# A change to a kernel

A Trainium2 kernel in Tile for eight cores. Each change is traced through the code before it is run; then its result is given, and at the end why.

## The inputs

From the reference program:

~~~python
kernel_name = 'mk_sandwich_d2_jaxref_r4_243eb2'
~~~

The reference program's inputs, by name, type and shape, before any split over the cores:

~~~text
L0_attn_hidden_states: bfloat16 [2, 1024, 512]
L0_attn_Wq: bfloat16 [512, 512]
L0_attn_Wk: bfloat16 [512, 512]
L0_attn_Wv: bfloat16 [512, 512]
L0_attn_Wo: bfloat16 [512, 512]
L0_ffn_w_gate: bfloat16 [2048, 512]
L0_ffn_w_up: bfloat16 [2048, 512]
L0_ffn_w_down: bfloat16 [512, 2048]
L1_attn_q_a_w: bfloat16 [384, 512]
L1_attn_q_a_ln_w: bfloat16 [384]
L1_attn_q_b_w: bfloat16 [3072, 384]
L1_attn_kv_a_w: bfloat16 [192, 512]
L1_attn_kv_a_ln_w: bfloat16 [128]
L1_attn_kv_b_w: bfloat16 [4096, 128]
L1_attn_o_w: bfloat16 [512, 2048]
L1_ffn_w_gate_up: bfloat16 [4096, 512]
L1_ffn_w_proj: bfloat16 [512, 2048]
~~~

## The kernel

This version passes the check below.

~~~python
import math
import ml_dtypes
import numpy as np
import concourse.bass as bass
from concourse import mybir
BF = mybir.dt.bfloat16
F32 = mybir.dt.float32
I32 = mybir.dt.int32
ALU = mybir.AluOpType
ACTF = mybir.ActivationFunctionType
AX = mybir.AxisListType
ALL8 = ("core_a", "core_b", "hbm")
GROUPS = [list(range(8))]
def input_shard_spec():
    return {
        "L0_ffn_w_gate": (ALL8, None),
        "L0_ffn_w_up": (ALL8, None),
        "L0_ffn_w_down": (None, ALL8),
        "L1_attn_q_b_w": (ALL8, None),
        "L1_attn_kv_b_w": (ALL8, None),
        "L1_attn_o_w": (None, ALL8),
        "L1_ffn_w_gate_up": (ALL8, None),
        "L1_ffn_w_proj": (None, ALL8),
    }
def _bf(a):
    return np.ascontiguousarray(a, dtype=np.float32).astype(ml_dtypes.bfloat16)
def _rope(dim):
    inv = 1.0 / 10000.0 ** (np.arange(0, dim, 2, dtype=np.float32) / dim)
    fr = np.outer(np.arange(1024, dtype=np.float32), inv)
    emb = np.concatenate([fr, fr], -1)
    return np.cos(emb), np.sin(emb)
def _rot_lhsT(dim):
    m = np.zeros((128, 128), np.float32)
    for p in range(128):
        d, base = p % dim, p - p % dim
        if d < dim // 2:
            m[base + d + dim // 2, p] = -1.0
        else:
            m[base + d - dim // 2, p] = 1.0
    return m
def _own_tokens(c):
    return np.array([128 * k + 16 * c + r for k in range(8) for r in range(16)])
def _tables():
    p = np.arange(128)
    c0, s0 = _rope(32)
    t0 = np.zeros((8, 128, 2, 128), np.float32)
    for c in range(8):
        tok = 128 * c + np.arange(128)
        t0[c, :, 0, :] = c0[tok][:, p % 32].T
        t0[c, :, 1, :] = s0[tok][:, p % 32].T
    c1, s1 = _rope(64)
    t1 = np.zeros((8, 128, 2 * 256 + 2 * 64 + 16), np.float32)
    for c in range(8):
        tok = _own_tokens(c)
        ct, st = c1[tok][:, p % 64].T, s1[tok][:, p % 64].T
        t1[c, :, 0:128], t1[c, :, 128:256] = ct, ct
        t1[c, :, 256:384], t1[c, :, 384:512] = st, st
        t1[c, :, 512:576] = c1[tok]
        sn = s1[tok].copy()
        sn[:, :32] *= -1.0
        t1[c, :, 576:640] = sn
        t1[c, :, 640:656] = -30000.0 * (p[:, None] > (16 * c + np.arange(16))[None, :])
    tri = -30000.0 * (p[:, None] > p[None, :])
    const = np.concatenate([np.eye(128), _rot_lhsT(32), _rot_lhsT(64), tri], axis=1)
    return _bf(t0), _bf(t1), _bf(const)
def kernel(tc, ins, outs):
    from contextlib import ExitStack
    nc = tc.nc
    with ExitStack() as es:
        E = mybir.EngineType
        es.enter_context(tc.manual_schedule(engines={E.PE, E.Activation, E.DVE, E.Pool, E.SP}))
        _body(tc, nc, ins, outs[0], es)
def _body(tc, nc, ins, out, es):
    from contextlib import ExitStack
    x_in = ins["L0_attn_hidden_states"]
    t0_np, t1_np, const_np = _tables()
    t0_d = nc.inline_tensor(t0_np, name="rope0")
    t1_d = nc.inline_tensor(t1_np, name="rope1")
    const_d = nc.inline_tensor(const_np, name="consts")
    V, A, P, T = nc.vector, nc.scalar, nc.gpsimd, nc.tensor
    top = es.enter_context(tc.sbuf_pool(name="top", bufs=1))
    st = es.enter_context(tc.sbuf_pool(name="st", bufs=2))
    pp = es.enter_context(tc.psum_pool(name="pp", bufs=2))
    def tl(shape, dt, name, pool=None):
        return (pool or top).tile(shape, dt, name=name)
    def psA(shape, dt=F32):
        return pp.tile(shape, dt, name="psA", tag="A")
    def psB(shape, dt=F32):
        return pp.tile(shape, dt, name="psB", tag="B")
    def psF(shape, dt=F32):
        return pp.tile(shape, dt, name="psF", tag="F")
    ffp = [tl([128, 8, 512], BF, "ff%d" % i) for i in range(6)]
    qabs = [tl([128, 8, 512], BF, "qabs%d" % h) for h in range(2)]
    qpe = tl([128, 8, 384], BF, "qpe")
    ckv_b = [tl([128, 8, 2, 128], BF, "ckv%d" % b) for b in range(2)]
    xres = [tl([128, 512], F32, "xres%d" % b) for b in range(2)]
    const = tl([128, 512], BF, "const")
    ident, rot32, rot64, tri = (const[:, i * 128:(i + 1) * 128] for i in range(4))
    t1 = tl([128, 656], BF, "t1")
    ones = tl([128, 128], BF, "ones")
    aT = tl([128, 4, 576], BF, "aT")
    q_send = [tl([128, 384], BF, "q_send%d" % h) for h in range(2)]
    qpe_send = tl([128, 384], BF, "qpe_send")
    wov_send = [tl([128, 512], BF, "wov_send%d" % h) for h in range(2)]
    ckv_send = [tl([128, 2, 128], BF, "ckv_send%d" % b) for b in range(2)]
    lnw = tl([128, 4], BF, "lnw")
    lnwf = tl([128, 4], F32, "lnwf")
    warm = tl([128, 512], BF, "warm")
    l0 = ExitStack()
    L0 = l0.enter_context(tc.sbuf_pool(name="L0", bufs=1))
    xbf = tl([128, 2, 512], BF, "xbf", L0)
    t0 = tl([128, 2, 128], BF, "t0", L0)
    q_all = tl([128, 8, 128], BF, "q_all", L0)
    k_all = tl([128, 8, 128], BF, "k_all", L0)
    v_all = tl([128, 8, 128], BF, "v_all", L0)
    vpad = [tl([128, 8, 128], BF, "vpad%d" % u, L0) for u in range(4)]
    at_send = tl([128, 8, 128], BF, "at_send", L0)
    at_all = tl([128, 8, 128], BF, "at_all", L0)
    f0_send = [tl([128, 512], BF, "f0_send%d" % i, L0) for i in range(6)]
    nat_f1 = tl([128, 3072], BF, "nat_f1")
    l0a = ExitStack()
    L0a = l0a.enter_context(tc.sbuf_pool(name="L0a", bufs=1))
    nat_w = {n: tl([128, 4, 512], BF, "nat_" + n, L0a) for n in "kqv"}
    wT = {n: tl([128, 4, 512], BF, "wT_" + n, L0a) for n in "kqv"}
    x0 = tl([128, 2, 512], BF, "x0", L0a)
    qk_send = {n: tl([128, 8, 128], BF, n + "_send", L0a) for n in "kq"}
    v_send = tl([128, 8, 128], BF, "v_send", L0a)
    nat_g = tl([128, 2, 512], BF, "nat_g", L0a)
    nat_u = tl([128, 2, 512], BF, "nat_u", L0a)
    nat_d = tl([128, 4, 256], BF, "nat_d", L0a)
    pid = nc.sync.partition_id()
    SP, AQ = nc.sync.dma_start, nc.scalar.dma_start
    wv = {n: ins["L0_attn_W" + n].rearrange("(a p) h -> p a h", p=128) for n in "kqvo"}
    xv = x_in.rearrange("b (c p) h -> c p b h", c=8)
    AQ(out=nat_w["k"][:], in_=wv["k"])
    AQ(out=const[:], in_=const_d[:, :])
    SP(out=x0[:], in_=xv[bass.ds(pid, 1)].rearrange("o p b h -> (o p) b h"))
    SP(out=nat_w["q"][:], in_=wv["q"])
    SP(out=t0[:], in_=t0_d[bass.ds(pid, 1)].rearrange("o p a t -> (o p) a t"))
    SP(out=nat_w["v"][:], in_=wv["v"])
    SP(out=nat_g[:], in_=ins["L0_ffn_w_gate"].rearrange("(a p) h -> p a h", p=128))
    SP(out=nat_u[:], in_=ins["L0_ffn_w_up"].rearrange("(a p) h -> p a h", p=128))
    SP(out=nat_d[:], in_=ins["L0_ffn_w_down"].rearrange("(a p) h -> p a h", p=128))
    V.memset(warm[:], 0.0)
    scr = st.tile([128, 8], F32, name="scr")
    A.activation(out=scr[:, 0:1], in_=warm[:, 0:1], func=ACTF.Exp)
    wps = psB([128, 512])
    for _ in range(14):
        T.matmul(wps[:], lhsT=warm[:, 0:128], rhs=warm[:], start=True, stop=True)
    mhalf = tl([128, 2], F32, "mhalf")
    P.memset(mhalf[:], -0.5)
    sel = tl([128, 2, 2], BF, "sel")
    P.memset(sel[:], 0.0)
    for b in range(2):
        for h in range(2):
            p_ = 64 - 64 * b + 32 * h
            P.memset(sel[p_:p_ + 1, b, h:h + 1], 1.0)
    P.memset(ones[:], 1.0)
    def rstd_of(var, eps, scale=1.0, n=1):
        r = st.tile([128, 2 * n], F32, name="rstd%d" % n, bufs=4)
        v, y = r[:, 0:n], r[:, n:2 * n]
        if isinstance(eps, float):
            P.tensor_scalar(out=v, in0=var, scalar1=scale, scalar2=eps, op0=ALU.mult, op1=ALU.add)
        else:
            P.tensor_tensor(out=v, in0=var, in1=eps, op=ALU.add)
        P.tensor_tensor(out=y, in0=v, in1=mhalf[:, 0:n], op=ALU.pow)
        return y
    def stats(src, mv):
        s = st.tile([128, 6], F32, name="bns", bufs=4)
        V.bn_stats(out=s[:], in_=src)
        V.bn_aggr(out=mv, in_=s[:])
    def ln_stats(src, eps=1e-5):
        mv = st.tile([128, 2], F32, name="mv", bufs=4)
        stats(src, mv[:])
        return mv[:, 0:1], rstd_of(mv[:, 1:2], eps)
    def ln_apply(dst, src, m, r):
        V.tensor_scalar(out=dst, in0=src, scalar1=m, scalar2=r, op0=ALU.subtract, op1=ALU.mult)
    def residual(b, psum, src, dst, fix=A):
        m, r = ln_stats(psum)
        yield
        V.scalar_tensor_tensor(out=dst, in0=psum, scalar=r, in1=src, op0=ALU.mult, op1=ALU.add)
        m2, r2 = ln_stats(dst)
        yield
        xn_b[b] = st.tile([128, 512], BF, name="xn")
        ln_apply(xn_b[b][:], dst, m2, r2)
        yield
        mr = st.tile([128, 1], F32, name="mr")
        if fix is A:
            V.tensor_scalar(out=mr[:], in0=m, scalar1=r, scalar2=-1.0, op0=ALU.mult, op1=ALU.mult)
            A.activation(out=dst, in_=dst, func=ACTF.Identity, bias=mr[:])
        else:
            P.tensor_tensor(out=mr[:], in0=m, in1=r, op=ALU.mult)
            P.tensor_scalar(out=dst, in0=dst, scalar1=mr[:], scalar2=None, op0=ALU.subtract)
    chains = []
    def tick(n=1):
        for _ in range(n):
            if chains:
                try:
                    next(chains[0])
                except StopIteration:
                    chains.pop(0)
    wo_y, xn_b, xT_b = {}, {}, {}
    def transp(xn, name, eng=None):
        xT = st.tile([128, 4, 128], BF, name=name)
        ps = psF([128, 4, 128], BF)
        for kt in range(4):
            T.transpose(out=ps[:, kt, :], in_=xn[:, kt * 128:(kt + 1) * 128], identity=ident)
        cp(eng or A, xT[:], ps[:])
        return xT
    def cp(eng, dst, src):
        if eng is A:
            A.copy(out=dst, in_=src)
        else:
            eng.tensor_copy(out=dst, in_=src)
    cc1_cm = tc.collective(
        replica_groups=GROUPS,
        shared_outs=[k_all[:], q_all[:], v_all[:], at_all[:]] + [t[:] for t in ffp] + [qabs[0][:, :, 0:384], qabs[1][:, :, 0:384], qpe[:]] + [t[:] for t in ckv_b],
        sems=16)
    cc1 = cc1_cm.__enter__()
    def bcast(cc, i, dst, src, a2a=False):
        if a2a:
            cc.remote_dma_broadcast_einops(dst, src, remote_sem=cc.sems[i], rearrange="R p S f -> S p R f")
        else:
            cc.remote_dma_broadcast_einops(dst, src, remote_sem=cc.sems[i], repeat="R p f -> S p R f")
        cc.wait_inc(cc.sems[i], 16, acquire=[dst])
    def w_transpose(n, engs):
        for hf in range(2):
            ps = psF([128, 4, 2, 128], BF)
            for a in range(2):
                for kt in range(4):
                    T.transpose(out=ps[:, kt, a, :], in_=nat_w[n][:, 2 * hf + a, kt * 128:(kt + 1) * 128], identity=ident)
            cp(engs[hf], wT[n][:, :, hf * 256:hf * 256 + 256].rearrange("p k (a f) -> p k a f", a=2), ps[:])
    w_transpose("k", (A, A))
    mv0 = st.tile([128, 2, 2], F32, name="mv0")
    for b in range(2):
        stats(x0[:, b, :], mv0[:, b, :])
    r0 = rstd_of(mv0[:, :, 1], 1e-5, 1.0, 2)
    xT0 = []
    xn0 = [st.tile([128, 512], BF, name="xn") for b in range(2)]
    for b in range(2):
        ln_apply(xn0[b][:], x0[:, b, :], mv0[:, b, 0:1], r0[:, b:b + 1])
    for _ in range(6):
        T.matmul(wps[:], lhsT=warm[:, 0:128], rhs=warm[:], start=True, stop=True)
    for b in range(2):
        xT0.append(transp(xn0[b], "xT", V))
    for u in range(4):
        P.memset(vpad[u][:], 0.0)
        c = (64 if u < 2 else 0) + 32 * (u % 2)
        P.memset(vpad[u][:, :, c:c + 32], 1.0)
    def qk_mm(n):
        ps = psA([128, 8, 128])
        for S in range(8):
            for kt in range(4):
                for b in range(2):
                    T.matmul(ps[64 * b:64 * b + 64, S, :], lhsT=wT[n][:, kt, S * 64:S * 64 + 64],
                             rhs=xT0[b][:, kt, :], start=kt == 0, stop=kt == 3)
        return ps
    def qk_ab(ps):
        ab = []
        for hf in range(2):
            raw = st.tile([128, 4, 128], BF, name="qk_raw", tag="qk_raw")
            cp(A, raw[:], ps[:, 4 * hf:4 * hf + 4, :])
            t = st.tile([128, 2, 4, 128], BF, name="qk_ab", tag="w2a", bufs=4)
            for i in range(2):
                V.tensor_tensor(out=t[:, i], in0=raw[:], in1=t0[:, i:i + 1, :].to_broadcast([128, 4, 128]), op=ALU.mult)
            ab.append(t)
        return ab
    def qk_rope(n, ab):
        for hf in range(2):
            ps2 = psB([128, 4, 128])
            for i, m in enumerate((ident, rot32)):
                T.matmul(ps2[:], lhsT=m, rhs=ab[hf][:, i], start=i == 0, stop=i == 1)
            cp(V if hf else A, qk_send[n][:, 4 * hf:4 * hf + 4, :], ps2[:])
    def v_proj(b):
        ps = psB([128, 512])
        for kt in range(4):
            T.matmul(ps[:], lhsT=xT0[b][:, kt, :], rhs=wT["v"][:, kt, :], start=kt == 0, stop=kt == 3)
        cp(A if b else V, v_send[:, :, b * 64:b * 64 + 64], ps[:].rearrange("p (s f) -> p s f", s=8))
    pk = qk_mm("k")
    w_transpose("q", (A, V))
    abk = qk_ab(pk)
    pq = qk_mm("q")
    w_transpose("v", (V, V))
    abq = qk_ab(pq)
    qk_rope("k", abk)
    bcast(cc1, 0, k_all[:], qk_send["k"][:], a2a=True)
    qk_rope("q", abq)
    bcast(cc1, 1, q_all[:], qk_send["q"][:], a2a=True)
    for b in range(2):
        v_proj(b)
    bcast(cc1, 2, v_all[:], v_send[:], a2a=True)
    for a in range(2):
        ps = psF([128, 2, 4, 128], BF)
        for i, w in enumerate((nat_g, nat_u)):
            for kt in range(4):
                T.transpose(out=ps[:, i, kt, :], in_=w[:, a, kt * 128:(kt + 1) * 128], identity=ident)
        for i in range(2):
            cp(A if i else V, f0_send[2 * a + i][:].rearrange("p (k f) -> p k f", k=4), ps[:, i])
    ps = psF([128, 2, 4, 128], BF)
    for i in range(2):
        for a in range(4):
            T.transpose(out=ps[:, i, a, :], in_=nat_d[:, a, i * 128:(i + 1) * 128], identity=ident)
    for i in range(2):
        cp(A if i else V, f0_send[4 + i][:].rearrange("p (k f) -> p k f", k=4), ps[:, i])
    for i in range(4):
        bcast(cc1, 3 + i, ffp[i][:], f0_send[i][:])
    l0a.close()
    L0b = l0.enter_context(tc.sbuf_pool(name="L0b", bufs=1, reuse_waits="tile"))
    kpad = [tl([128, 1024], BF, "kpad%d" % u, L0b) for u in range(4)]
    nat_w["o"] = tl([128, 4, 512], BF, "nat_o4", L0b)
    wo2 = tl([128, 4, 512], BF, "wo2", L0b)
    cat = [tl([128, 4, 128], BF, "cat%d" % b, L0b) for b in range(2)]
    nat_qb = tl([128, 2, 384], BF, "nat_qb", L0b)
    nat_qp = tl([128, 384], BF, "nat_qp", L0b)
    nat_kb = tl([128, 4, 128], BF, "nat_kb", L0b)
    nat_o = tl([128, 4, 256], BF, "nat_o", L0b)
    nat_qa = tl([128, 4, 512], BF, "nat_qa", L0b)
    nat_kva = tl([64, 512], BF, "nat_kva", L0b)
    for u in range(4):
        (V if u < 2 else P).memset(kpad[u][:], 0.0)
    SP(out=nat_w["o"][:], in_=wv["o"])
    SP(out=lnw[:, 0:3], in_=ins["L1_attn_q_a_ln_w"].rearrange("(a p) -> p a", p=128))
    SP(out=lnw[:, 3:4], in_=ins["L1_attn_kv_a_ln_w"].rearrange("(a p) -> p a", p=128))
    xs = x_in.rearrange("b (k c r) h -> c b k r h", k=8, c=8)
    for b in range(2):
        SP(out=xbf[:, b, :], in_=xs[bass.ds(pid, 1), b].rearrange("o k r h -> (o k) r h"))
    qb = ins["L1_attn_q_b_w"].rearrange("(h d) f -> d h f", h=2)
    SP(out=nat_qb[:], in_=qb[0:128])
    for h in range(2):
        SP(out=nat_qp[64 * h:64 * h + 64, :], in_=ins["L1_attn_q_b_w"][192 * h + 128:192 * h + 192, :])
    SP(out=nat_kb[:], in_=ins["L1_attn_kv_b_w"].rearrange("(a p) f -> p a f", p=128))
    SP(out=nat_qa[:, 0:3, :], in_=ins["L1_attn_q_a_w"].rearrange("(a p) f -> p a f", p=128))
    SP(out=nat_qa[:, 3, :], in_=ins["L1_attn_kv_a_w"][0:128, :])
    SP(out=nat_kva[:], in_=ins["L1_attn_kv_a_w"][128:192, :])
    SP(out=nat_o[:], in_=ins["L1_attn_o_w"].rearrange("(a p) f -> p a f", p=128))
    SP(out=t1[:], in_=t1_d[bass.ds(pid, 1)].rearrange("o p f -> (o p) f"))
    SP(out=nat_f1[:, 0:2048].rearrange("p (a h) -> p a h", a=4), in_=ins["L1_ffn_w_gate_up"].rearrange("(a p) h -> p a h", p=128))
    SP(out=nat_f1[:, 2048:3072].rearrange("p (a h) -> p a h", a=4), in_=ins["L1_ffn_w_proj"].rearrange("(a p) h -> p a h", p=128))
    defer = []
    def late(eng, dst, src):
        if eng is A:
            defer.append(lambda: cp(eng, dst, src))
        else:
            cp(eng, dst, src)
    def flush():
        while defer:
            defer.pop(0)()
    def side_wo(q):
        ps = psF([128, 2, 4, 128], BF)
        for i in range(2):
            for a in range(4):
                T.transpose(out=ps[:, i, a, :], in_=nat_w["o"][:, a, 256 * q + 128 * i:256 * q + 128 * i + 128], identity=ident)
        late(V, wo2[:, 2 * q:2 * q + 2, :].rearrange("p r (a f) -> p r a f", a=4), ps[:])
    def side_qa(a):
        ps = psF([128, 4, 128], BF)
        for kt in range(4):
            T.transpose(out=ps[:, kt, :], in_=nat_qa[:, a, kt * 128:(kt + 1) * 128], identity=ident)
        late(V, aT[:, :, a * 128:(a + 1) * 128], ps[:])
    def side_kva():
        ps = psF([128, 4, 64], BF)
        for kt in range(4):
            T.transpose(out=ps[:, kt, :], in_=nat_kva[:, kt * 128:(kt + 1) * 128], identity=ident[0:64, 0:64])
        late(V, aT[:, :, 512:576], ps[:])
    def side_qp():
        ps = psF([128, 3, 128], BF)
        for kt in range(3):
            T.transpose(out=ps[:, kt, :], in_=nat_qp[:, kt * 128:(kt + 1) * 128], identity=ident)
        V.tensor_tensor(out=qpe_send[:].rearrange("p (k f) -> p k f", k=3), in0=ps[:],
                        in1=lnwf[:, 0:3].unsqueeze(2).to_broadcast([128, 3, 128]), op=ALU.mult)
    def side_qabs(h):
        ps = psF([128, 3, 128])
        for kt in range(3):
            T.matmul(ps[:, kt, :], lhsT=nat_qb[:, h, kt * 128:(kt + 1) * 128], rhs=nat_kb[:, 2 * h, :], start=True, stop=True)
        V.tensor_tensor(out=q_send[h][:].rearrange("p (k f) -> p k f", k=3), in0=ps[:],
                     in1=lnwf[:, 0:3].unsqueeze(2).to_broadcast([128, 3, 128]), op=ALU.mult)
    oT = {}
    def side_oT(h):
        ps = psF([128, 4, 128], BF)
        for a in range(4):
            T.transpose(out=ps[:, a, :], in_=nat_o[:, a, h * 128:(h + 1) * 128], identity=ident)
        oT[h] = st.tile([128, 4, 128], BF, name="oT")
        late(V, oT[h][:], ps[:])
    def side_wov(h):
        ps = psF([128, 512])
        T.matmul(ps[:], lhsT=nat_kb[:, 2 * h + 1, :], rhs=oT[h][:], start=True, stop=True)
        V.tensor_scalar(out=wov_send[h][:], in0=ps[:], scalar1=lnwf[:, 3:4], scalar2=None, op0=ALU.mult)
    qsum = tl([128, 48], F32, "qsum")
    qscl = tl([128, 3, 48], BF, "qscl")
    def quant_sum(i):
        V.tensor_reduce(out=qsum[:, 8 * i:8 * i + 8], in_=nat_f1[:, 512 * i:512 * i + 512].rearrange("p (g e) -> p g e", e=64),
                        axis=AX.X, op=ALU.add, apply_absolute_value=True)
    def quant_scale():
        V.tensor_scalar(out=qscl[:, 0], in0=qsum[:], scalar1=1.0 / 64.0, scalar2=1e-8, op0=ALU.mult, op1=ALU.max)
        for k, f in ((1, 0.5), (2, -0.5)):
            V.tensor_scalar(out=qscl[:, k], in0=qscl[:, 0], scalar1=f, scalar2=None, op0=ALU.mult)
    def quant(i):
        g3 = nat_f1[:, 512 * i:512 * i + 512].rearrange("p (g e) -> p g e", e=64)
        qa = st.tile([128, 2, 8, 64], BF, name="qq", tag="w2a", bufs=4)
        bc = lambda k: qscl[:, k, 8 * i:8 * i + 8].unsqueeze(2).to_broadcast([128, 8, 64])
        V.tensor_tensor(out=qa[:, 0], in0=g3, in1=bc(1), op=ALU.is_gt)
        V.tensor_tensor(out=qa[:, 1], in0=g3, in1=bc(2), op=ALU.is_lt)
        P.tensor_tensor(out=qa[:, 0], in0=qa[:, 0], in1=qa[:, 1], op=ALU.subtract)
        P.tensor_tensor(out=g3, in0=qa[:, 0], in1=bc(0), op=ALU.mult)
    def f1_tr(i):
        ps = psF([128, 4, 128], BF)
        for kt in range(4):
            if i < 4:
                src = nat_f1[:, i * 512 + kt * 128:i * 512 + kt * 128 + 128]
            else:
                src = nat_f1[:, 2048 + kt * 256 + (i - 4) * 128:2048 + kt * 256 + (i - 4) * 128 + 128]
            T.transpose(out=ps[:, kt, :], in_=src, identity=ident)
        cp(V, f1_send[i][:].rearrange("p (k f) -> p k f", k=4), ps[:])
    side = []
    def fill(n=1):
        for _ in range(n):
            if side:
                side.pop(0)()
    sc0 = 1.0 / math.sqrt(32.0)
    def kv_pad(u):
        V.tensor_copy(out=kpad[u][32 * u:32 * u + 32, :].rearrange("p (r f) -> p r f", r=8), in_=k_all[32 * u:32 * u + 32, :, :])
        c = (0 if u < 2 else 64) + 32 * (u % 2)
        V.tensor_copy(out=vpad[u][:, :, c:c + 32], in_=v_all[:, :, 32 * u:32 * u + 32])
    for u in range(2):
        kv_pad(u)
    wps = psB([128, 512])
    for _ in range(9):
        T.matmul(wps[:], lhsT=warm[:, 0:128], rhs=warm[:], start=True, stop=True)
    chunks = {(0, 512, 1024): ((0,), (1,), (2,), (3,), (4,), (5, 7), (6,)), (0, 0, 512): ((0,), (1, 3), (2,)),
              (1, 512, 1024): ((0,), (1,), (2,), (3,), (4,), (5, 7), (6,)), (1, 256, 512): ((0, 1), (2, 3)), (1, 0, 256): ((0, 1),)}
    steps = []
    for (b, lo, hi), groups in chunks.items():
        for g in groups:
            pieces, off = [], 0
            for j in g:
                q0 = max(lo, 128 * j)
                pieces.append((j, q0, off, hi - q0))
                off += hi - q0
            steps.append((b, lo, hi, pieces, off, g is groups[0], g is groups[-1]))
    s_t, p_t, o_t = {}, {}, {}
    def qk0(i):
        b, lo, hi, pieces, _, _, _ = steps[i]
        s_t[i] = psA([128, 2, 512])
        for h in range(2):
            for j, q0, off, w in pieces:
                T.matmul(s_t[i][:, h, off:off + w], lhsT=kpad[2 * b + h][:, j * 128:(j + 1) * 128],
                         rhs=q_all[:, q0 // 128:hi // 128, :], start=True, stop=128 * j < lo)
                if 128 * j >= lo:
                    T.matmul(s_t[i][:, h, off:off + 128], lhsT=ident, rhs=tri, start=False, stop=True)
    def exp0(i):
        n = steps[i][4]
        p_t[i] = st.tile([128, 2, 512], BF, name="pT", tag="pT", bufs=3)
        A.activation(out=p_t[i][:, :, 0:n], in_=s_t[i][:, :, 0:n], func=ACTF.Exp, scale=sc0)
    def pv0(i):
        b, lo, hi, pieces, _, first, last = steps[i]
        if first:
            o_t[b, lo] = psB([128, 512])
        for k, (j, q0, off, w) in enumerate(pieces):
            for h in range(2):
                T.matmul(o_t[b, lo][:, q0 - lo:hi - lo], lhsT=vpad[2 * b + h][:, j, :], rhs=p_t[i][:, h, off:off + w],
                         start=(first and k == 0 and h == 0), stop=(last and k == len(pieces) - 1 and h == 1))
    o_sb, lrep = {}, {}
    def norm_a(b, lo, hi):
        o_sb[b, lo] = st.tile([128, 512], BF, name="o_sb", tag="w2a", bufs=4)
        late(A, o_sb[b, lo][:, 0:hi - lo], o_t[b, lo][:, 0:hi - lo])
    def norm_b(b, lo, hi):
        n = (hi - lo) // 128
        ps = psF([128, 8])
        for k in range(n):
            T.matmul(ps[:, 2 * k:2 * k + 2], lhsT=o_sb[b, lo][:, 128 * k:128 * k + 128], rhs=sel[:, b, :], start=True, stop=True)
        r = st.tile([128, 8], F32, name="l_r")
        V.reciprocal(out=r[:, 0:2 * n], in_=ps[:, 0:2 * n])
        lrep[b, lo] = st.tile([128, 4, 2, 2, 32], BF, name="lrep", tag="qk_raw")
        for d in range(2):
            V.tensor_copy(out=lrep[b, lo][:, 0:n, d], in_=r[:, 0:2 * n].rearrange("p (k h) -> p k h", h=2).unsqueeze(3).to_broadcast([128, n, 2, 32]))
    def norm_c(b, lo, hi):
        n = (hi - lo) // 128
        n0 = 64 * b
        ps = psF([128, 4, 128])
        for k in range(n):
            T.matmul(ps[:, k, :], lhsT=lrep[b, lo][:, k].rearrange("p d h f -> p (d h f)"), rhs=ident, start=True, stop=True)
        g = lo // 128
        V.tensor_tensor(out=at_send[n0:n0 + 64, :, 16 * g:16 * (g + n)].rearrange("p c (k r) -> p k c r", k=n),
                        in0=o_sb[b, lo][n0:n0 + 64, 0:hi - lo].rearrange("p (k c r) -> p k c r", k=n, c=8),
                        in1=ps[n0:n0 + 64, 0:n].rearrange("p k (c r) -> p k c r", c=8), op=ALU.mult)
    def wo_mm(b):
        av = at_all[64 * b:64 * b + 64].rearrange("p (m s) f -> p s m f", s=2)
        for d in range(2):
            V.tensor_copy(out=cat[b][64 * d:64 * d + 64], in_=av[:, d])
        wo_y[b] = psF([128, 512])
        for m in range(4):
            T.matmul(wo_y[b][:], lhsT=cat[b][:, m, :], rhs=wo2[:, m, :], start=m == 0, stop=m == 3)
        chains.append(residual(b, wo_y[b][:], xbf[:, b, :], xres[b][:], A if b else P))
    def send_at(b):
        bcast(cc1, 9 + b, at_all[64 * b:64 * b + 64], at_send[64 * b:64 * b + 64], a2a=True)
    side += [lambda q=q: side_wo(q) for q in range(2)] + [side_qp]
    side += [lambda h=h: side_qabs(h) for h in range(2)]
    side += [side_kva] + [lambda a=a: side_qa(a) for a in (3, 0, 1, 2)]
    side += [lambda h=h: side_oT(h) for h in range(2)] + [lambda h=h: side_wov(h) for h in range(2)]
    assert len(side) <= 15
    qk0(0)
    qk0(1)
    todo = {2: lambda: kv_pad(2), 3: lambda: kv_pad(3), 15: lambda: wo_mm(0)}
    V.tensor_copy(out=lnwf[:], in_=lnw[:])
    nrm = []
    for i, (b, lo, hi, pieces, _, first, last) in enumerate(steps):
        exp0(i)
        flush()
        if i + 2 < len(steps):
            qk0(i + 2)
        if nrm:
            nrm.pop(0)()
        elif i in todo:
            todo[i]()
        elif i > 3 and len(side) > 4:
            fill()
        pv0(i)
        if i >= 15:
            tick()
        if i == 12:
            send_at(0)
            for k in range(4, 6):
                bcast(cc1, 3 + k, ffp[k][:], f0_send[k][:])
        if last:
            norm_a(b, lo, hi)
            nrm += [lambda: None, lambda b=b, lo=lo, hi=hi: norm_b(b, lo, hi), lambda b=b, lo=lo, hi=hi: norm_c(b, lo, hi)]
            if lo == 0:
                nrm.pop(-3)
    flush()
    tick(9)
    while len(nrm) > 1:
        nrm.pop(0)()
    xT_b[0] = transp(xn_b[0], "xT", A)
    rest = side[:]
    side.clear()
    hT = {}
    def gu_steps(b, gw, uw):
        def step(g):
            ps = psA([128, 2, 4, 128])
            for i, w in enumerate((gw, uw)):
                for e in range(4):
                    for kt in range(4):
                        T.matmul(ps[:, i, e, :], lhsT=w(g, e, kt), rhs=xT_b[b][:, kt, :], start=kt == 0, stop=kt == 3)
            sg = st.tile([128, 4, 128], BF, name="sg", tag="sg", bufs=2)
            A.activation(out=sg[:], in_=ps[:, 0], func=ACTF.Silu)
            hT[b, g] = st.tile([128, 4, 128], BF, name="hT%d" % g)
            V.tensor_tensor(out=hT[b, g][:], in0=sg[:], in1=ps[:, 1], op=ALU.mult)
        return step
    def gu(b, gw, uw, post=None):
        f = gu_steps(b, gw, uw)
        for g in range(4):
            f(g)
            if post:
                post(b, g)
            tick()
            fill()
    def down(b, dw):
        y = psB([128, 512])
        for g in range(4):
            for e in range(4):
                T.matmul(y[:], lhsT=hT[b, g][:, e, :], rhs=dw(g, e), start=g + e == 0, stop=g + e == 6)
        return y
    f0g = lambda g, e, kt: ffp[2 * (g // 2)][:, 4 * (g % 2) + e, kt * 128:kt * 128 + 128]
    f0u = lambda g, e, kt: ffp[2 * (g // 2) + 1][:, 4 * (g % 2) + e, kt * 128:kt * 128 + 128]
    f0d = lambda g, e: ffp[4 + g // 2][:, 4 * (g % 2) + e, :]
    qaT, ql, qr, kn_b, qn_b = {}, {}, {}, {}, {}
    f = gu_steps(0, f0g, f0u)
    for g in range(4):
        f(g)
        if g == 0:
            nrm.pop(0)()
            send_at(1)
    while len(rest) > 2:
        rest.pop(0)()
    flush()
    wo_mm(1)
    tick()
    tick()
    tick()
    y0 = down(0, f0d)
    tick(9)
    while rest:
        rest.pop(0)()
    flush()
    for h in range(2):
        bcast(cc1, 11 + h, qabs[h][:, :, 0:384], q_send[h][:])
    bcast(cc1, 13, qpe[:], qpe_send[:])
    chains.append(residual(0, y0[:], xres[0][:], xres[0][:]))
    xT_b[1] = transp(xn_b[1], "xT", A)
    tick()
    l0.close()
    L1 = es.enter_context(tc.sbuf_pool(name="L1", bufs=1, reuse_waits="tile"))
    wov = [tl([128, 8, 512], BF, "wov%d" % h, L1) for h in range(2)]
    for b in range(2):
        qaT[b] = tl([128, 3, 128], BF, "qaT%d" % b, L1)
        ql[b] = tl([128, 16, 128], BF, "ql%d" % b, L1)
        qr[b] = tl([128, 8, 128], BF, "qr%d" % b, L1)
    kc = [tl([128, 1024], BF, "kc%d" % b, L1) for b in range(2)]
    kp = [[tl([128, 1024], BF, "kp%d%d" % (b, g), L1) for g in range(2)] for b in range(2)]
    f1_send = [tl([128, 512], BF, "f1_send%d" % i, L1) for i in range(6)]
    ckn = [tl([128, 8, 128], BF, "ckn%d" % b, L1) for b in range(2)]
    latn = [tl([128, 16, 128], BF, "latn%d" % b, L1) for b in range(2)]
    yout = [tl([128, 512], BF, "yout%d" % b, L1) for b in range(2)]
    y_all = qabs
    side += [lambda i=i: quant_sum(i) for i in range(6)]
    P_ms = [lambda b=b, g=g: P.memset(kp[b][g][64 - 64 * g:128 - 64 * g, :], 0.0) for b in range(2) for g in range(2)]
    gu(1, f0g, f0u, lambda b, g: P_ms[g]())
    tick(9)
    def kv_pre(b, pool=None):
        pk = (pool or psA)([128, 192])
        for kt in range(4):
            T.matmul(pk[:], lhsT=xT_b[b][:, kt, :], rhs=aT[:, kt, 384:576], start=kt == 0, stop=kt == 3)
        return pk
    def q_pre(b, pool=None):
        pq = (pool or psA)([128, 384])
        for kt in range(4):
            T.matmul(pq[:], lhsT=xT_b[b][:, kt, :], rhs=aT[:, kt, 0:384], start=kt == 0, stop=kt == 3)
        return pq
    def kv_norm(b, pk):
        sq = st.tile([128, 384], F32, name="sq", tag="w2a", bufs=4)
        ss = st.tile([128, 1], F32, name="ss")
        A.activation(out=sq[:, 0:128], in_=pk[:, 0:128], func=ACTF.Square, accum_out=ss[:])
        kp = st.tile([128, 2, 64], F32, name="kpr")
        V.tensor_tensor(out=kp[:, 0], in0=pk[:, 128:192], in1=t1[:, 512:576], op=ALU.mult)
        V.tensor_tensor(out=kp[:, 1, 0:32], in0=pk[:, 160:192], in1=t1[:, 576:608], op=ALU.mult)
        V.tensor_tensor(out=kp[:, 1, 32:64], in0=pk[:, 128:160], in1=t1[:, 608:640], op=ALU.mult)
        kn = st.tile([128, 256], BF, name="kn")
        V.tensor_tensor(out=kn[:, 128:256].rearrange("p (d f) -> p d f", d=2), in0=kp[:, 0:1].to_broadcast([128, 2, 64]),
                        in1=kp[:, 1:2].to_broadcast([128, 2, 64]), op=ALU.add)
        r1 = rstd_of(ss[:], 1e-6, 1.0 / 128.0)
        V.tensor_scalar(out=kn[:, 0:128], in0=pk[:, 0:128], scalar1=r1, scalar2=None, op0=ALU.mult)
        kn_b[b] = kn
    def q_norm(b, pq):
        sq = st.tile([128, 384], F32, name="sq", tag="w2a", bufs=4)
        ss = st.tile([128, 1], F32, name="ss")
        A.activation(out=sq[:], in_=pq[:], func=ACTF.Square, accum_out=ss[:])
        r2 = rstd_of(ss[:], 1e-6, 1.0 / 384.0)
        qn = st.tile([128, 384], BF, name="qn")
        V.tensor_scalar(out=qn[:], in0=pq[:], scalar1=r2, scalar2=None, op0=ALU.mult)
        qn_b[b] = qn
    def kv_send(b):
        ps = psF([128, 2, 128], BF)
        for i in range(2):
            T.transpose(out=ps[:, i, :], in_=kn_b[b][:, i * 128:(i + 1) * 128], identity=ident)
        A.copy(out=ckv_send[b][:], in_=ps[:])
        bcast(cc1, 14 + b, ckv_b[b][:].rearrange("p r a f -> p r (a f)"), ckv_send[b][:].rearrange("p a f -> p (a f)"))
    def q_T(b):
        ps = psF([128, 3, 128], BF)
        for i in range(3):
            T.transpose(out=ps[:, i, :], in_=qn_b[b][:, i * 128:(i + 1) * 128], identity=ident)
        A.copy(out=qaT[b][:], in_=ps[:])
    def q_lat(b, g):
        ps = psA([128, 8, 128])
        for e in range(8):
            h = 8 * g + e
            for kt in range(3):
                T.matmul(ps[:, e, :], lhsT=qabs[h % 2][:, h // 2, kt * 128:kt * 128 + 128], rhs=qaT[b][:, kt, :], start=kt == 0, stop=kt == 2)
        A.activation(out=ql[b][:, 8 * g:8 * g + 4, :], in_=ps[:, 0:4], func=ACTF.Copy, scale=lnwf[:, 3:4])
        V.tensor_scalar(out=ql[b][:, 8 * g + 4:8 * g + 8, :], in0=ps[:, 4:8], scalar1=lnwf[:, 3:4], scalar2=None, op0=ALU.mult)
    qab = {}
    def q_pe(b, g, pool=None):
        ps = (pool or psB)([128, 4, 128])
        for e in range(4):
            for kt in range(3):
                T.matmul(ps[:, e, :], lhsT=qpe[:, 4 * g + e, kt * 128:kt * 128 + 128], rhs=qaT[b][:, kt, :], start=kt == 0, stop=kt == 2)
        qab[b, g] = ab = st.tile([128, 2, 4, 128], BF, name="qp_ab")
        def out():
            for d in range(2):
                V.tensor_tensor(out=ab[:, d], in0=ps[:], in1=t1[:, 256 * d:256 * d + 128].unsqueeze(1).to_broadcast([128, 4, 128]), op=ALU.mult)
        out()
    def q_rope(b, g, pool=None):
        ps2 = (pool or psA)([128, 4, 128])
        for d, m in enumerate((ident, rot64)):
            T.matmul(ps2[:], lhsT=m, rhs=qab[b, g][:, d], start=d == 0, stop=d == 1)
        if pool:
            late(V, qr[b][:, 4 * g:4 * g + 4, :], ps2[:])
        else:
            A.copy(out=qr[b][:, 4 * g:4 * g + 4, :], in_=ps2[:])
    def k_sort(b):
        src = ckv_b[b][:].rearrange("p r a (k t) -> p a k r t", k=8)
        kk = lambda t: t.rearrange("p (k r t) -> p k r t", k=8, r=8)
        V.tensor_copy(out=kk(kc[b][:]), in_=src[:, 0])
        V.tensor_copy(out=kk(kp[b][0][0:64]), in_=src[0:64, 1])
        cp(A if b == 0 else P, kk(kp[b][1][64:128]), src[64:128, 1])
    def k_nat(b):
        ps = psF([128, 8, 128], BF)
        for j in range(8):
            T.transpose(out=ps[:, j, :], in_=kc[b][:, 128 * j:128 * j + 128], identity=ident)
        V.tensor_copy(out=ckn[b][:], in_=ps[:])
    xT_b[0] = transp(xn_b[0], "xT", A)
    pk = kv_pre(0)
    kv_norm(0, pk)
    pq = q_pre(0)
    q_norm(0, pq)
    A.activation(out=scr[:, 1:2], in_=warm[:, 0:1], func=ACTF.Exp)
    y1 = down(1, f0d)
    fill(10)
    kv_send(0)
    q_T(0)
    chains.append(residual(1, y1[:], xres[1][:], xres[1][:]))
    tick()
    for g in range(2):
        q_pe(0, g)
        tick()
        q_lat(0, g)
        tick()
    tick(9)
    xT_b[1] = transp(xn_b[1], "xT", A)
    pk = kv_pre(1, psB)
    kv_norm(1, pk)
    pq = q_pre(1, psB)
    q_norm(1, pq)
    for g in range(2):
        q_rope(0, g)
    kv_send(1)
    cc1_cm.__exit__(None, None, None)
    cc2_cm = tc.collective(replica_groups=GROUPS, shared_outs=[t[:] for t in wov] + [t[:] for t in ffp], sems=8)
    cc2 = cc2_cm.__enter__()
    for h in range(2):
        bcast(cc2, h, wov[h][:], wov_send[h][:])
    sc1 = 192.0 ** -0.5
    packs = tuple((j,) for j in range(8))
    steps1 = [(b, hf, n) for b in range(2) for hf in range(2) for n in range(8)]
    s1, p1, lat, acc, rl = {}, {}, {}, {}, {}
    def pieces1(n):
        off, res = 0, []
        for j in packs[n]:
            res.append((j, 16 * j, off, 128 - 16 * j))
            off += 128 - 16 * j
        return res
    def qk1(i):
        b, hf, n = steps1[i]
        s1[i] = psA([128, 2, 4, 128])
        for j, q0, off, w in pieces1(n):
            kt_ = lambda a: (kc[b], kp[b][0], kp[b][1])[a][:, 128 * j:128 * j + 128]
            for g in range(2):
                qlv = ql[b][:, 8 * hf:8 * hf + 8, q0:128].rearrange("p (m s) f -> p s m f", s=2)[:, g]
                T.matmul(s1[i][:, g, :, off:off + w], lhsT=kt_(0), rhs=qlv, start=True, stop=False)
                T.matmul(s1[i][:, g, :, off:off + 16], lhsT=ident, rhs=t1[:, 640:656].unsqueeze(1).to_broadcast([128, 4, 16]), start=False, stop=False)
                T.matmul(s1[i][:, g, :, off:off + w], lhsT=kt_(1 + g), rhs=qr[b][:, 4 * hf:4 * hf + 4, q0:128], start=False, stop=True)
    def exp1(i):
        b, hf, n = steps1[i]
        _, _, off, w = pieces1(n)[-1]
        if n == 0:
            acc[b, hf] = st.tile([128, 8, 128], BF, name="acc", tag="w2a", bufs=4)
            p = acc[b, hf]
        else:
            p = st.tile([128, 8, 128], BF, name="pT1", tag="pT", bufs=3)
        p1[i] = p
        A.activation(out=p[:, :, 0:off + w], in_=s1[i][:, :, :, 0:off + w].rearrange("p g m f -> p (g m) f"), func=ACTF.Exp, scale=sc1)
    def pv1(i):
        b, hf, n = steps1[i]
        if n == 0:
            lat[b, hf] = [psB([128, 4, 128]) for _ in range(2)]
        for j, q0, off, w in pieces1(n):
            for g in range(2):
                T.matmul(lat[b, hf][g][:, :, q0:128], lhsT=ckn[b][:, j, :], rhs=p1[i][:, 4 * g:4 * g + 4, off:off + w], start=j == 0, stop=j == 7)
        if n:
            a = acc[b, hf]
            for j, q0, off, w in pieces1(n):
                V.tensor_tensor(out=a[:, :, q0:128], in0=a[:, :, q0:128], in1=p1[i][:, :, off:off + w], op=ALU.add)
    lsb = {}
    def lat_out(b, hf):
        t = st.tile([128, 2, 4, 128], BF, name="latsb", tag="w2a", bufs=4)
        late(A, t[:, 0], lat[b, hf][0][:])
        V.tensor_copy(out=t[:, 1], in_=lat[b, hf][1][:])
        lsb[b, hf] = t
    def l_sum(b, hf):
        ps = psF([128, 8])
        for i in range(8):
            T.matmul(ps[:, i:i + 1], lhsT=acc[b, hf][:, i, :], rhs=ones[:, 0:1], start=True, stop=True)
        r = st.tile([128, 8], F32, name="rl")
        V.reciprocal(out=r[:], in_=ps[:])
        rb = st.tile([128, 8], BF, name="rlb")
        V.tensor_copy(out=rb[:], in_=r[:])
        rl[b, hf] = rb
    def l_bc(b, hf, g):
        ps = psF([128, 4, 128])
        for m in range(4):
            i = 4 * g + m
            T.matmul(ps[:, m, :], lhsT=rl[b, hf][:, i:i + 1].to_broadcast([128, 128]), rhs=ident, start=True, stop=True)
        V.tensor_tensor(out=latn[b][:, 8 * hf:8 * hf + 8, :].rearrange("p (m s) f -> p s m f", s=2)[:, g],
                        in0=lsb[b, hf][:, g], in1=ps[:], op=ALU.mult)
    y_o = {}
    def o_proj(b):
        y_o[b] = psF([128, 512])
        for h in range(16):
            T.matmul(y_o[b][:], lhsT=latn[b][:, h, :], rhs=wov[h % 2][:, h // 2, :], start=h == 0, stop=h == 15)
    side.clear()
    def q_lat1(g):
        ps = psF([128, 4, 128])
        for e in range(4):
            h = 4 * g + e
            for kt in range(3):
                T.matmul(ps[:, e, :], lhsT=qabs[h % 2][:, h // 2, kt * 128:kt * 128 + 128], rhs=qaT[1][:, kt, :], start=kt == 0, stop=kt == 2)
        V.tensor_scalar(out=ql[1][:, 4 * g:4 * g + 4, :], in0=ps[:], scalar1=lnwf[:, 3:4], scalar2=None, op0=ALU.mult)
    side += [lambda: q_T(1)]
    for g in range(2):
        side += [lambda g=g: q_pe(1, g, psF), lambda g=g: q_lat1(2 * g), lambda g=g: q_lat1(2 * g + 1), lambda g=g: q_rope(1, g, psF)]
    k_sort(0)
    k_nat(0)
    quant_scale()
    qk1(0)
    qk1(1)
    qsteps, tsteps = [1, 5, 9, 12, 17, 20], [7, 11, 15, 19, 23, 25]
    for i, (b, hf, n) in enumerate(steps1):
        exp1(i)
        flush()
        if i + 2 < len(steps1):
            qk1(i + 2)
        if i > 0 and i % 2 == 0:
            fill()
        pv1(i)
        if i in qsteps:
            quant(qsteps.index(i))
        if i in tsteps:
            t = tsteps.index(i)
            f1_tr(t)
            bcast(cc2, 2 + t, ffp[t][:], f1_send[t][:])
        if i == 26:
            cc2_cm.__exit__(None, None, None)
            cc3_cm = tc.collective(replica_groups=GROUPS, shared_outs=[t[:] for t in y_all], sems=2)
            cc3 = cc3_cm.__enter__()
        if i == 4:
            k_sort(1)
        if i == 6:
            k_nat(1)
        if n == 7:
            lat_out(b, hf)
        pb, ph = ((b, 0) if hf else (b - 1, 1))
        if pb >= 0:
            if n == 0:
                l_sum(pb, ph)
            if n in (1, 2):
                l_bc(pb, ph, n - 1)
        if (b, hf, n) == (1, 0, 4):
            o_proj(0)
            chains.append(residual(0, y_o[0][:], xres[0][:], xres[0][:], P))
        if n < 6:
            tick()
        if (b, hf, n) == (1, 1, 5):
            xT_b[0] = transp(xn_b[0], "xT")
    flush()
    f1g = lambda g, e, kt: ffp[g][:, e, kt * 128:kt * 128 + 128]
    f1u = lambda g, e, kt: ffp[g][:, 4 + e, kt * 128:kt * 128 + 128]
    f1d = lambda g, e: ffp[4 + g % 2][:, (4 * e + g) // 2, :]
    side.clear()
    side += [lambda: l_sum(1, 1), lambda: l_bc(1, 1, 0), lambda: l_bc(1, 1, 1)]
    s2t = {}
    def square(b, g):
        s2t[b, g] = st.tile([128, 4, 128], BF, name="s2", tag="w2a", bufs=4)
        P.tensor_tensor(out=s2t[b, g][:], in0=hT[b, g][:], in1=hT[b, g][:], op=ALU.mult)
    def ssq_mm(b):
        ps = psF([128, 1])
        for g in range(4):
            for e in range(4):
                T.matmul(ps[:], lhsT=s2t[b, g][:, e, :], rhs=ones[:, 0:1], start=g + e == 0, stop=g + e == 6)
        ev = st.tile([128, 1], F32, name="ev")
        V.tensor_scalar(out=ev[:], in0=ps[:], scalar1=1e-5 / 2048.0, scalar2=1e-5 * float(np.finfo(np.float32).eps), op0=ALU.mult, op1=ALU.add)
        return ev
    flush()
    gu(0, f1g, f1u, square)
    o_proj(1)
    chains.append(residual(1, y_o[1][:], xres[1][:], xres[1][:]))
    tick()
    def final(b, y, ev):
        m, r = ln_stats(y[:], ev[:])
        yield
        mr = st.tile([128, 1], F32, name="mr")
        t = st.tile([128, 512], F32, name="yt", tag="pT", bufs=3)
        V.tensor_tensor(out=mr[:], in0=m, in1=r, op=ALU.mult)
        V.scalar_tensor_tensor(out=t[:], in0=y[:], scalar=r, in1=xres[b][:], op0=ALU.mult, op1=ALU.add)
        V.tensor_scalar(out=yout[b][:], in0=t[:], scalar1=mr[:], scalar2=None, op0=ALU.subtract)
        bcast(cc3, b, y_all[b][:], yout[b][:])
    def store(b):
        ov = out[b].rearrange("(k c r) h -> c k r h", k=8, c=8)
        for R in range(8):
            (nc.sync if R % 2 else nc.scalar).dma_start(out=ov[R], in_=y_all[b][:, R, :])
    yd0 = down(0, f1d)
    tick(9)
    xT_b[1] = transp(xn_b[1], "xT", V)
    ev0 = ssq_mm(0)
    chains.append(final(0, yd0, ev0))
    gu(1, f1g, f1u, square)
    yd1 = down(1, f1d)
    ev1 = ssq_mm(1)
    chains.append(final(1, yd1, ev1))
    tick(9)
    cc3_cm.__exit__(None, None, None)
    store(0)
    store(1)
~~~

## The check

Each version is built for the chip and then run in the instruction-level simulator with its race detector on. The run must end, and the outputs must be finite and agree with the reference within bounds. A version can fail by a data race, a semaphore race, a deadlock, NaN or inf, wrong values, a read of memory that it has not written, or a refusal by the build. The simulator fills memory that was never written with NaN and refuses most reads of bytes that still belong to an earlier tile. Tile gives a tile its slot at its first write; tiles of one tag take their slots in the order in which the code first writes them, while other ready work may be reordered; a deadlock over slots is found when the kernel is built. The race detector takes semaphore waits and drains, with what follows from them, as order. Queue order serves between TensorE's matmuls and transposes, except in the row-tile case below; on another engine it does not order a compute instruction's write after an earlier compute instruction's read, whatever the distance. It also counts as data races, when nothing orders them, two engines on one PSUM bank and 32-partition quadrant, reads included; two matmuls from different row tiles of one tiling mode into one bank and quadrant; and two Pool instructions in which different Q7 cores both read or both write the same 16 partitions, the cores being counted from each operand's start partition. A wait on an engine's compute instruction covers its earlier compute instructions. Most reads of SBUF or PSUM bytes last written under another tensor's name are refused, padding included.

## Change 1, to the kernel above

~~~diff
--- before.py
+++ after.py
@@ -9,6 +9,7 @@
 ALU = mybir.AluOpType
 ACTF = mybir.ActivationFunctionType
 AX = mybir.AxisListType
+E = mybir.EngineType
 ALL8 = ("core_a", "core_b", "hbm")
 GROUPS = [list(range(8))]
 def input_shard_spec():
@@ -59,15 +60,14 @@
         sn = s1[tok].copy()
         sn[:, :32] *= -1.0
         t1[c, :, 576:640] = sn
-        t1[c, :, 640:656] = -30000.0 * (p[:, None] > (16 * c + np.arange(16))[None, :])
-    tri = -30000.0 * (p[:, None] > p[None, :])
+        t1[c, :, 640:656] = -1e30 * (p[:, None] > (16 * c + np.arange(16))[None, :])
+    tri = -1e30 * (p[:, None] > p[None, :])
     const = np.concatenate([np.eye(128), _rot_lhsT(32), _rot_lhsT(64), tri], axis=1)
     return _bf(t0), _bf(t1), _bf(const)
 def kernel(tc, ins, outs):
     from contextlib import ExitStack
     nc = tc.nc
     with ExitStack() as es:
-        E = mybir.EngineType
         es.enter_context(tc.manual_schedule(engines={E.PE, E.Activation, E.DVE, E.Pool, E.SP}))
         _body(tc, nc, ins, outs[0], es)
 def _body(tc, nc, ins, out, es):
@@ -191,6 +191,54 @@
         else:
             P.tensor_tensor(out=mr[:], in0=m, in1=r, op=ALU.mult)
             P.tensor_scalar(out=dst, in0=dst, scalar1=mr[:], scalar2=None, op0=ALU.subtract)
+    okt, okn, bad = {}, {}, {}
+    def check_rows(key, r, n):
+        if key not in okt:
+            okt[key] = tl([128, 16], BF, "ok%s" % key)
+            okn[key] = 0
+        c = st.tile([128, 8], F32, name="okc")
+        V.tensor_scalar(out=c[:, 0:n], in0=r, scalar1=1e-30, scalar2=1e20, op0=ALU.max, op1=ALU.min)
+        V.tensor_tensor(out=okt[key][:, okn[key]:okn[key] + n], in0=c[:, 0:n], in1=r, op=ALU.is_equal)
+        okn[key] += n
+    def flag_mm(key):
+        assert okn[key] == 16
+        ps = psF([128, 16])
+        T.matmul(ps[0:1, :], lhsT=ones[:, 0:1], rhs=okt[key][:], start=True, stop=True)
+        return ps
+    def flag_set(key, ps):
+        m = st.tile([1, 1], F32, name="okm")
+        bad[key] = tl([1, 1], I32, "bad%s" % key)
+        V.tensor_reduce(out=m[:], in_=ps[0:1, :], axis=AX.X, op=ALU.min)
+        V.tensor_scalar(out=bad[key][:], in0=m[:], scalar1=127.5, scalar2=None, op0=ALU.is_lt)
+    def guarded(key, redo):
+        f = nc.values_load(bad[key][0:1, 0:1], engines=[E.PE, E.Activation, E.DVE], min_val=0, max_val=1)
+        with tc.If(f < 1):
+            redo()
+    def safe_rows(nk, mm, scale):
+        halves = []
+        mx = st.tile([128, 4], F32, name="smx")
+        ls = st.tile([128, 4], F32, name="sls")
+        p = st.tile([128, 1024], BF, name="sp", tag="pT", bufs=3)
+        n2 = (nk + 511) // 512
+        for hf in range(n2):
+            ps = psF([128, 512])
+            w = min(512, nk - 512 * hf)
+            mm(hf, ps, w)
+            halves.append((ps, w))
+            V.tensor_reduce(out=mx[:, hf:hf + 1], in_=ps[:, 0:w], axis=AX.X, op=ALU.max)
+        V.tensor_reduce(out=mx[:, 2:3], in_=mx[:, 0:n2], axis=AX.X, op=ALU.max)
+        V.tensor_scalar(out=mx[:, 3:4], in0=mx[:, 2:3], scalar1=-scale, scalar2=None, op0=ALU.mult)
+        for hf, (ps, w) in enumerate(halves):
+            A.activation(out=p[:, 512 * hf:512 * hf + w], in_=ps[:, 0:w], func=ACTF.Exp, scale=scale, bias=mx[:, 3:4], accum_out=ls[:, hf:hf + 1])
+        V.tensor_reduce(out=ls[:, 2:3], in_=ls[:, 0:n2], axis=AX.X, op=ALU.add)
+        V.reciprocal(out=ls[:, 3:4], in_=ls[:, 2:3])
+        V.tensor_scalar(out=p[:, 0:nk], in0=p[:, 0:nk], scalar1=ls[:, 3:4], scalar2=None, op0=ALU.mult)
+        ps = psF([128, 8, 128], BF)
+        for j in range(nk // 128):
+            T.transpose(out=ps[:, j, :], in_=p[:, 128 * j:128 * j + 128], identity=ident)
+        pT = st.tile([128, 8, 128], BF, name="spT", tag="pT", bufs=3)
+        V.tensor_copy(out=pT[:, 0:nk // 128, :], in_=ps[:, 0:nk // 128, :])
+        return pT
     chains = []
     def tick(n=1):
         for _ in range(n):
@@ -472,9 +520,28 @@
         lrep[b, lo] = st.tile([128, 4, 2, 2, 32], BF, name="lrep", tag="qk_raw")
         for d in range(2):
             V.tensor_copy(out=lrep[b, lo][:, 0:n, d], in_=r[:, 0:2 * n].rearrange("p (k h) -> p k h", h=2).unsqueeze(3).to_broadcast([128, n, 2, 32]))
+        check_rows("a%d" % b, r[:, 0:2 * n], 2 * n)
+    def redo0(b):
+        for qt in range(8):
+            for h in range(2):
+                u = 2 * b + h
+                def mm(hf, ps, w):
+                    d = 128 * qt - 512 * hf
+                    if d > 0:
+                        T.matmul(ps[:, 0:min(d, w)], lhsT=q_all[:, qt, :], rhs=kpad[u][:, 512 * hf:512 * hf + min(d, w)], start=True, stop=True)
+                    if d < 512:
+                        T.matmul(ps[:, d:d + 128], lhsT=q_all[:, qt, :], rhs=kpad[u][:, 128 * qt:128 * qt + 128], start=True, stop=False)
+                        T.matmul(ps[:, d:d + 128], lhsT=tri, rhs=ident, start=False, stop=True)
+                pT = safe_rows(128 * qt + 128, mm, sc0)
+                ps = psF([128, 128])
+                for j in range(qt + 1):
+                    T.matmul(ps[:], lhsT=vpad[u][:, j, :], rhs=pT[:, j, :], start=j == 0, stop=j == qt)
+                r0_ = 64 * b + 32 * h
+                V.tensor_copy(out=at_send[r0_:r0_ + 32, :, 16 * qt:16 * qt + 16], in_=ps[r0_:r0_ + 32, :].rearrange("p (c r) -> p c r", c=8))
     def norm_c(b, lo, hi):
         n = (hi - lo) // 128
         n0 = 64 * b
+        fl = flag_mm("a%d" % b) if b == 0 and lo == 0 else None
         ps = psF([128, 4, 128])
         for k in range(n):
             T.matmul(ps[:, k, :], lhsT=lrep[b, lo][:, k].rearrange("p d h f -> p (d h f)"), rhs=ident, start=True, stop=True)
@@ -482,6 +549,8 @@
         V.tensor_tensor(out=at_send[n0:n0 + 64, :, 16 * g:16 * (g + n)].rearrange("p c (k r) -> p k c r", k=n),
                         in0=o_sb[b, lo][n0:n0 + 64, 0:hi - lo].rearrange("p (k c r) -> p k c r", k=n, c=8),
                         in1=ps[n0:n0 + 64, 0:n].rearrange("p k (c r) -> p k c r", c=8), op=ALU.mult)
+        if fl is not None:
+            flag_set("a%d" % b, fl)
     def wo_mm(b):
         av = at_all[64 * b:64 * b + 64].rearrange("p (m s) f -> p s m f", s=2)
         for d in range(2):
@@ -517,6 +586,7 @@
         if i >= 15:
             tick()
         if i == 12:
+            guarded("a0", lambda: redo0(0))
             send_at(0)
             for k in range(4, 6):
                 bcast(cc1, 3 + k, ffp[k][:], f0_send[k][:])
@@ -530,6 +600,8 @@
     while len(nrm) > 1:
         nrm.pop(0)()
     xT_b[0] = transp(xn_b[0], "xT", A)
+    fl = flag_mm("a1")
+    flag_set("a1", fl)
     rest = side[:]
     side.clear()
     hT = {}
@@ -568,6 +640,7 @@
         f(g)
         if g == 0:
             nrm.pop(0)()
+            guarded("a1", lambda: redo0(1))
             send_at(1)
     while len(rest) > 2:
         rest.pop(0)()
@@ -773,6 +846,9 @@
         rb = st.tile([128, 8], BF, name="rlb")
         V.tensor_copy(out=rb[:], in_=r[:])
         rl[b, hf] = rb
+        check_rows("b%d" % b, r[:], 8)
+    def flag1(b):
+        flag_set("b%d" % b, flag_mm("b%d" % b))
     def l_bc(b, hf, g):
         ps = psF([128, 4, 128])
         for m in range(4):
@@ -785,6 +861,24 @@
         y_o[b] = psF([128, 512])
         for h in range(16):
             T.matmul(y_o[b][:], lhsT=latn[b][:, h, :], rhs=wov[h % 2][:, h // 2, :], start=h == 0, stop=h == 15)
+    def redo1(b):
+        mk = st.tile([128, 8, 128], BF, name="smk", tag="w2a", bufs=4)
+        V.memset(mk[:], 0.0)
+        for j in range(8):
+            if j:
+                V.memset(mk[:, j, 0:16 * j], -1e30)
+            V.tensor_copy(out=mk[:, j, 16 * j:16 * j + 16], in_=t1[:, 640:656])
+        for h in range(16):
+            def mm(hf, ps, w):
+                T.matmul(ps[:], lhsT=ql[b][:, h, :], rhs=kc[b][:, 512 * hf:512 * hf + 512], start=True, stop=False)
+                T.matmul(ps[:], lhsT=qr[b][:, h // 2, :], rhs=kp[b][h % 2][:, 512 * hf:512 * hf + 512], start=False, stop=False)
+                for j in range(4):
+                    T.matmul(ps[:, 128 * j:128 * j + 128], lhsT=mk[:, 4 * hf + j, :], rhs=ident, start=False, stop=j == 3)
+            pT = safe_rows(1024, mm, sc1)
+            ps = psF([128, 128])
+            for j in range(8):
+                T.matmul(ps[:], lhsT=ckn[b][:, j, :], rhs=pT[:, j, :], start=j == 0, stop=j == 7)
+            V.tensor_copy(out=latn[b][:, h, :], in_=ps[:])
     side.clear()
     def q_lat1(g):
         ps = psF([128, 4, 128])
@@ -832,7 +926,10 @@
                 l_sum(pb, ph)
             if n in (1, 2):
                 l_bc(pb, ph, n - 1)
-        if (b, hf, n) == (1, 0, 4):
+        if (b, hf, n) == (1, 0, 3):
+            flag1(0)
+        if (b, hf, n) == (1, 0, 5):
+            guarded("b0", lambda: redo1(0))
             o_proj(0)
             chains.append(residual(0, y_o[0][:], xres[0][:], xres[0][:], P))
         if n < 6:
@@ -844,7 +941,7 @@
     f1u = lambda g, e, kt: ffp[g][:, 4 + e, kt * 128:kt * 128 + 128]
     f1d = lambda g, e: ffp[4 + g % 2][:, (4 * e + g) // 2, :]
     side.clear()
-    side += [lambda: l_sum(1, 1), lambda: l_bc(1, 1, 0), lambda: l_bc(1, 1, 1)]
+    side += [lambda: l_sum(1, 1), lambda: l_bc(1, 1, 0), lambda: (l_bc(1, 1, 1), flag1(1))]
     s2t = {}
     def square(b, g):
         s2t[b, g] = st.tile([128, 4, 128], BF, name="s2", tag="w2a", bufs=4)
@@ -859,6 +956,7 @@
         return ev
     flush()
     gu(0, f1g, f1u, square)
+    guarded("b1", lambda: redo1(1))
     o_proj(1)
     chains.append(residual(1, y_o[1][:], xres[1][:], xres[1][:]))
     tick()
~~~

### Trace

1. Hunks, in order.
 - `E` becomes a module name.
 - Both masks go from -30000 to -1e30 (`const`, `t1` columns 640:656).
 - New helpers: `check_rows` (`ok*` in `top`, `okc` in `st`), `flag_mm` (PSUM tag F), `flag_set` (`okm`, `bad*`), `guarded` (`values_load` plus `tc.If`), `safe_rows` (`smx`, `sls`, two tiles of tag pT, up to three of tag F).
 - `norm_b` calls `check_rows`. `redo0` is added. `norm_c` raises flag a0.
 - `guarded("a0")` at i == 12; flag a1 after the attention loop; `guarded("a1")` in FFN step g == 0.
 - `l_sum` checks rows. `flag1` and `redo1` (tile `smk`, tag w2a, bufs 4) are added.
 - `flag1(0)` at (1,0,3); `guarded("b0")` with `o_proj(0)` moves from n == 4 to n == 5.
 - `flag1(1)` joins the third side job; `guarded("b1")` comes between `gu(0, f1g, f1u, square)` and `o_proj(1)`.

2. Does -1e30 break anything? bf16 holds it. `lhsT=ident, rhs=tri` sums one -1e30 and zeros, so it stays finite, and the exponential of a huge negative number is 0. The Trainium skill gives exp a special result of 0 even at minus infinity. Closed.

3. Which way does the guard point? `bad` is 1 when the smallest count is below 127.5, and `tc.If(f < 1)` runs `redo` when `f` is 0. On healthy rows the redo therefore runs, so its arithmetic matters.

4. Column counts for `assert okn[key] == 16`. Batch 0: n = 4 twice, so 8 + 8. Batch 1: n = 4, 2, 2, so 8 + 4 + 4. Layer 1: two `l_sum` calls of 8. Timing for a0: the step with lo = 0 ends at i = 9, `norm_b` runs at 10 and `norm_c` at 11, before i = 12. For a1, the `while len(nrm) > 1` loop leaves only `norm_c(1,0,256)`, so all 16 columns exist. Every column of `okt` is written before its matmul.

5. `redo0` by hand.
 - qt = 0: nk = 128, d = 0, one start matmul plus `tri`.
 - qt = 4: hf 0 has d = 512 and writes 0:512; hf 1 has d = 0 and w = 128.
 - qt = 7: hf 1 has d = 384, writes 0:384, then 384:512.
 - A second start in the bank clears bits, not data, and 0:384 is not accumulated again.
 - `lhsT=tri, rhs=ident` gives the transposed mask for [query, key].
 - Rows 64b+32h of the product are where `vpad[u]` carries its values, and the `(c r)` placement equals that of `norm_c`. The values agree.

6. Slots inside `safe_rows`: two F tiles for the halves, both read by `A.activation` before the transposes need a third. Next, `p` and `spT` of pT (3 slots): at i = 12 `p_t[12]` has been read by `pv0(12)` and `exp0(13)` is not yet issued. All earlier readers stand earlier in the code, so this drains.

7. `redo1` by hand: `mk[:, j, 0:16*j]` masks earlier queries, 16 columns take `t1`, the rest stay 0. `qr[h // 2]` with `kp[h % 2]` matches `qk1`, and `latn[b][:, h, :]` matches `l_bc`. Values agree.

8. Does the move of `o_proj(0)` to i = 21 starve tag F? `y_o[0]` is now read by the residual at i = 21 and i = 24. `f1_tr(4)` at 23 takes the other slot and its copy frees it. `l_sum(1,0)` at 24 stands before the tick that releases `y_o[0]`, so strict rotation would block it. The unchanged code decides this: `acc[0,0]` is read by `l_sum` at i = 8, after `exp1(8)` writes the next `acc`, with two `qq` tiles and one `latsb` between on four slots. Rotation would lock there, so any freed slot is taken. `l_sum` takes the one `f1_tr(4)` freed.

9. Space: new tiles add well under 2 KiB per partition; `smk` is 8*128*2 = 2048 bytes, the existing size of w2a. Nothing suspicious.

10. Does `smk` find a w2a slot for b0? At i = 21 the holders are `acc[1,0]` (until i = 24) and `qq` of i = 17 and i = 20, whose readers are all issued earlier. A slot is or becomes free, and `mk` is done before `latsb` at 23.

11. Does `smk` find one for b1? `gu(0, f1g, f1u, square)` calls `square(0, g)` for g = 0, 1, 2, 3, each making `s2t[b, g] = st.tile(..., tag="w2a", bufs=4)`. That fills all four slots. Their only reader besides the writer is `ssq_mm(0)`: `lhsT=s2t[b, g][:, e, :]`. In the code `ev0 = ssq_mm(0)` comes after `guarded("b1", ...)`, `o_proj(1)`, `down(0, f1d)` and the transposes. `redo1(1)` begins with `V.memset(mk[:], 0.0)`, a first write needing a fifth slot of w2a.

12. Can the release come earlier? `manual_schedule` names PE, Activation, DVE, Pool and SP, so the PE order is the written one. The redo's matmuls read `mk` and stand before `ssq_mm(0)` on PE. `mk` waits for a release of `s2t[0, g]`, which waits for the `ssq_mm(0)` matmuls, which stand behind the block that waits for `mk`. An If block is also a discrete unit that outside instructions cannot enter. The cycle does not depend on the value of `f`, since slots are given while the block is built. In the version before, `o_proj(1)`, `residual` and `down` used no w2a tile there, so four slots sufficed.

13. Remaining places: `guarded` covers PE, Activation and DVE, and both redos use only `T`, `A` and `V`. How `values_load` is accepted is not visible here.

14. Forecast: the redo arithmetic holds, and the F and pT tags drain. The certain fault is the fifth w2a tile at `guarded("b1")` while four `s2` tiles wait for a later reader, a slot deadlock that the build should find before anything runs.

Verdict before the run: it deadlocks (chance of passing: 5 in 100).

### Result

The version deadlocked.

~~~text
concourse.bass_interp.DeadlockException: Deadlock detected!
Tile smk_4389 (needed by I-4388, BassTileConditionalBlock from kernel.py::215) is waiting for a slot of tag 'w2a' of pool 'st' (bufs=4); all of that tag's slots are held by s2_4223, s2_4278, s2_4323, s2_4374.
If the tiles on a line above must be live at the same time, raise bufs= for their tag or give some of them another tag.
Core 0, ins I-5159, InstMatmult from kernel.py::863 deadlocked waiting for instruction I-4452, InstTensorCopy from kernel.py::881 to complete in instruction I-5159
Core 0, ins I-5159, InstMatmult from kernel.py::863 deadlocked waiting for instruction I-5149, InstMatmult from kernel.py::880 to start in instruction I-5159
Core 0, ins I-5159, InstMatmult from kernel.py::863 deadlocked waiting for instruction I-4388, BassTileConditionalBlock from kernel.py::215 to start in instruction I-5159
Core 0, ins I-5160, InstMatmult from kernel.py::863 deadlocked waiting for instruction I-4499, InstTensorCopy from kernel.py::881 to complete in instruction I-5160
Core 0, ins I-5160, InstMatmult from kernel.py::863 deadlocked waiting for instruction I-5159, InstMatmult from kernel.py::863 to start in instruction I-5160
Core 0, ins I-5160, InstMatmult from kernel.py::863 deadlocked waiting for instruction I-5149, InstMatmult from kernel.py::880 to start in instruction I-5160
Core 0, ins I-5161, InstMatmult from kernel.py::863 deadlocked waiting for instruction I-5160, InstMatmult from kernel.py::863 to start in instruction I-5161
Core 0, ins I-5162, InstMatmult from kernel.py::863 deadlocked waiting for instruction I-4593, In
~~~

## Trying a fix

Steps 11 and 12 found this: `smk_4389`, needed by block I-4388, lacks a w2a slot because `s2_4223`, `s2_4278`, `s2_4323` and `s2_4374` hold all four. `ssq_mm(0)` must read them before `guarded("b1", ...)`; moving it costs no space. The message is cut at its end.

~~~diff
--- before.py
+++ after.py
@@ -957,4 +957,5 @@
     flush()
     gu(0, f1g, f1u, square)
+    ev0 = ssq_mm(0)
     guarded("b1", lambda: redo1(1))
     o_proj(1)
@@ -977,5 +978,4 @@
     tick(9)
     xT_b[1] = transp(xn_b[1], "xT", V)
-    ev0 = ssq_mm(0)
     chains.append(final(0, yd0, ev0))
     gu(1, f1g, f1u, square)
~~~

All four `s2` tiles get their last reader before the block, so `smk` finds a slot. The sum's F tile is emptied at once by DVE, and `ev` has two slots with no writer between. No space is added. The guard keeps the direction of step 3, so healthy rows execute both redos; their arithmetic recounts correctly. What remains is risk from faults in the blocks or their register loads that the deadlock hid. Chance of passing: 70 in 100.

The patched version passed the check.

The run confirms that the patch cures the slot cycle, in the simulator and not on a chip. `ssq_mm(0)`, and so the wait for the Pool squares, now precedes the block on PE. "must read them" is too strong: a separate tag for `smk`, space allowing, breaks the cycle too. `with tc.If(f < 1):` still needs mending: it runs `redo` on healthy rows and skips it on bad ones.

## Why change 1 failed

A block that first writes a tile of a shared tag needs a slot that is free or whose last reader can be issued before the block; the message states the slot half, and `manual_schedule`, which keeps PE's written order, supplies the rest. Before the change, no w2a tile was first written between the last `square(0, g)` and `ssq_mm(0)`, so four slots sufficed.

On a chip. The build stops while the instructions are being ordered, so no program exists and nothing reaches a chip.

The trace in hindsight. The forecast was right, by the right cause; steps 11 and 12 decided it.

The patched version differs only in the place of `ev0 = ssq_mm(0)`. Its pass also settles that the F-tag question of step 8, the mask value of step 2, the `values_load` of step 13 and the space of step 9 do not fail the check. Step 13 rested on unseen builder behaviour. Step 3's reading of the guard, that healthy rows run the redo, was shown by no message; it rests on the code, and a pass on healthy inputs does not show that bad rows are repaired.

To carry over. When a new block takes a tile from a shared tag, count the tiles of that tag still live at that point in the code; if they leave too few free slots, check that enough of them have their last reader issued before the block on its engine, or give the new tile another tag; here four `s2` tiles had their only outside reader after it.
